# A change to a kernel

A Trainium2 kernel in raw Bass. Each change is traced through the code before it is run; then its result is given, and at the end why.

## The inputs

From the reference program:

~~~python
kernel_name = 'mk_xattn_ffn_d2_seqx_r4_b1fe95'
~~~

The reference program's inputs, by name, type and shape:

~~~text
x: float32 [4, 512, 256]
ctx_1024: float32 [4, 1024, 256]
mask_BxS2_bk0: bool [4, 1024]
L0_xattn_ln_x_g: float32 [256]
L0_xattn_ln_x_b: float32 [256]
L0_xattn_ln_l_g: float32 [256]
L0_xattn_ln_l_b: float32 [256]
L0_xattn_q_gamma: float32 [64]
L0_xattn_k_gamma: float32 [64]
L0_xattn_W_q: float32 [256, 256]
L0_xattn_W_kv: float32 [256, 512]
L0_xattn_W_out: float32 [256, 256]
L0_xattn_b_out: float32 [256]
L0_ffn_gate_w: float32 [16, 256]
L0_ffn_w_gate: float32 [16, 256, 128]
L0_ffn_w_up: float32 [16, 256, 128]
L0_ffn_w_down: float32 [16, 128, 256]
L0_ffn_ws_gate: float32 [256, 128]
L0_ffn_ws_up: float32 [256, 128]
L0_ffn_ws_down: float32 [128, 256]
L1_ffn_ln1_weight: float32 [256]
L1_ffn_ln1_bias: float32 [256]
L1_ffn_ln2_weight: float32 [256]
L1_ffn_ln2_bias: float32 [256]
L1_ffn_qkv_weight: float32 [384, 256]
L1_ffn_proj_weight: float32 [256, 256]
L1_ffn_router_weight: float32 [16, 256]
L1_ffn_moe_w1: float32 [16, 512, 256]
L1_ffn_moe_w2: float32 [16, 256, 512]
~~~

## The kernel

This version passes the check below. Parts that the changes do not touch are left out, as marked.

~~~python
from contextlib import ExitStack
import numpy as np
import concourse.bass as bass
from concourse import mybir
F32 = mybir.dt.float32
F32R = mybir.dt.float32r
F16 = mybir.dt.float16
I32 = mybir.dt.int32
U32 = mybir.dt.uint32
U8 = mybir.dt.uint8
ALU = mybir.AluOpType
ACT = mybir.ActivationFunctionType
AX = mybir.AxisListType
P = 128
B, S, D = 4, 512, 256
KC = D // P
TB = S // P
NT = B * TB
# ... lines 19 to 24 left out
E = 16
# ... lines 26 to 28 left out
NSLOT0 = (2 * NT * P + E * (P - 1)) // P
# ... lines 30 to 40 left out
ROWS = {"b_out": (0, D), "ln2_w": (D, D), "ln2_b": (2 * D, D), "gamma_q": (3 * D, DH0), "gamma_k": (3 * D + DH0, DH0)}
NROW = 3 * D + 2 * DH0
NSTEP = NT + 10
# ... lines 44 to 47 left out
def bc(ap, axis, n):
    a = ap.unsqueeze(axis)
    shape = list(a.shape)
    shape[axis] = n
    return a.broadcast_to(shape)
class BankRing:
    def __init__(self, banks, n, unit_done, evacuated):
        self.banks, self.n, self.unit_done, self.evac = banks, n, unit_done, evacuated
# ... lines 56 to 68 left out
    def wait_done(self, eng, key):
        eng.wait_ge(self.unit_done, self.done(key))
    def wait_evacuated(self, eng, key):
        eng.wait_ge(self.evacuated(key), self.unit[key] // self.n + 1)
def build(nc, a, out):
    ctx = ExitStack()
    with ctx:
        def sb(name, shape, dt=F32):
            return ctx.enter_context(nc.sbuf_tensor(name, shape, dt))
        def sem(name):
            return ctx.enter_context(nc.semaphore(name))
# ... lines 80 to 83 left out
        before = sb("before", [P, P], F16)
        ones16 = sb("ones16", [P, P], F16)
        iota = sb("iota", [P, P])
        token_id = sb("token_id", [P, NT])
# ... lines 88 to 91 left out
        mv = sb("mv", [P, 4, TB, 2])
        st = sb("st", [P, TB, 6])
        rstd = sb("rstd", [P, 4, TB])
        nwt = sb("nwt", [P, 2, 3, 48])
        lnt = sb("lnt", [P, 2, TB])
# ... lines 97 to 114 left out
        rrow = sb("rrow", [P, NT, 2])
        rtile = sb("rtile", [P, NT, 2])
        rowhot = sb("rowhot", [P, NT, 2, P], F16)
        tilehot = sb("tilehot", [P, NT, 2, 48], F16)
# ... lines 119 to 135 left out
        hT = place(at, "hT", [P, KC, NT * P])
# ... lines 137 to 142 left out
        hn = place(at, "hn", [P, 1, TB, D])
# ... lines 144 to 148 left out
        ctx_in = place(at, "ctx_in", [P, 2, TB, D])
        xn = place(at, "xn", [P, 2, TB, D])
# ... lines 151 to 185 left out
        un = place(at, "un", [P, B, D])
        uT = place(at, "uT", [P, KC, B * P])
# ... lines 188 to 191 left out
        dn = place(at, "dn", [P, B, D])
        dT = place(at, "dT", [P, KC, B * P])
        hid = place(at, "hid", [P, 2, B, D])
        l_n = place(at, "l_n", [P, B, D])
        lT = place(at, "lT", [P, KC, B * P])
# ... lines 197 to 221 left out
        y_rows = nc.dram_tensor("y_rows", (NSLOT0 * P, D), F32).ap()
        x_loaded = [sem(f"x_loaded{b}") for b in range(B)]
        ctx_loaded = [sem(f"ctx_loaded{i}") for i in range(2)]
        small_loaded = sem("small_loaded")
        wa_loaded = sem("wa_loaded")
        wb_loaded = sem("wb_loaded")
        consts_made = sem("consts_made")
        dve_step = sem("dve_step")
# ... lines 230 to 236 stand in the diff
        rkey_ready = sem("rkey_ready")
        rq_ready = sem("rq_ready")
        qdup_ready = sem("qdup_ready")
        qhi_ready = sem("qhi_ready")
        exp_consts_ready = sem("exp_consts_ready")
        pv_done = sem("pv_done")
        psums_added = sem("psums_added")
        attn_evacuated = sem("attn_evacuated")
        x_updated = sem("x_updated")
        hn_stored = sem("hn_stored")
        picks_ready = sem("picks_ready")
        rrow_ready = sem("rrow_ready")
        rowhot_ready = sem("rowhot_ready")
        out_stored = sem("out_stored")
# ... lines 251 to 257 stand in the diff
        gathered = [sem(f"gathered{i}") for i in range(NXG)]
        silu_ready = sem("silu_ready")
        y_stored = [sem(f"y_stored{i}") for i in range(3)]
        y_gathered = [sem(f"y_gathered{i}") for i in range(NYG)]
        combined = sem("combined")
        ctx_n_loaded = sem("ctx_n_loaded")
        ctx_t_loaded = sem("ctx_t_loaded")
# ... lines 265 to 271 left out
        l_stored = sem("l_stored")
# ... lines 273 to 283 left out
        ring = BankRing(ring_psum, NRING, unit_done, evacuated)
# ... lines 285 to 287 left out
        def row(name):
            o, n = ROWS[name]
            return rows[:, o:o + n]
# ... lines 291 to 297 left out
        for i in range(NSTEP):
# ... lines 299 to 304 left out
        ln_at = {k: i for i, k in enumerate(ln_order)}
# ... lines 306 to 309 left out
        def add_shared(pool, t):
            ring.wait_evacuated(pool, ("sy", t))
            pool.tensor_tensor(x[:, t, :], x[:, t, :], ysb[:, t % 2, :], ALU.add).then_inc(shared_added, 1)
        block = ctx.enter_context(nc.Block())
        @block.tensor
        def _(pe):
            def transposes(g):
                pe.wait_ge(ln_applied, ln_at[g] + 1)
                for k in range(KC):
                    bank = ring.take(pe, ("xT", g, k))
                    for t in range(TB):
                        last = pe.transpose(bank[:, t * P:(t + 1) * P], xn[:, g % 2, t, k * P:(k + 1) * P], ident[:, :])
                    last.then_inc(unit_done, 1)
            def projections(g):
                for k in range(KC):
                    ring.wait_evacuated(pe, ("xT", g, k))
# ... lines 326 to 395 left out
            def expert_norm_transposes(b):
                pe.wait_ge(ln_applied, ln_at["h", b] + 1)
                for k in range(KC):
                    bank = ring.take(pe, ("hT", b, k))
                    for t in range(TB):
                        last = pe.transpose(bank[:, t * P:(t + 1) * P], hn[:, 0, t, k * P:(k + 1) * P], ident[:, :])
                    last.then_inc(unit_done, 1)
            def router(b):
                for k in range(KC):
                    ring.wait_evacuated(pe, ("hT", b, k))
                bank = ring.take(pe, ("gate", b))
                for t in range(TB):
                    for k in range(KC):
                        last = pe.matmul(bank[:, t * E:(t + 1) * E], hT[:, k, (TB * b + t) * P:(TB * b + t + 1) * P],
# ... lines 410 to 459 left out
            def shared_up(t):
                bank = ring.take(pe, ("sgu", t))
                for k in range(KC):
                    last = pe.matmul(bank[:, 0:2 * M0], hT[:, k, t * P:(t + 1) * P], sh_gu[:, k, :],
# ... lines 464 to 480 left out
                if i >= 2:
                    shared_down(i - 2)
            def slot_sources(key, n):
                bank = ring.take(pe, key)
                for t in range(NT):
                    for k in range(2):
                        last = pe.matmul(bank[:, 0:n], rowhot[:, t, k, :], tilehot[:, t, k, 0:n],
# ... lines 488 to 494 stand in the diff
                pe.wait_ge(gathered[s % NXG], 16 * (s // NXG + 1))
                bank = ring.take(pe, ("xgT", s))
                for k in range(KC):
                    last = pe.transpose(bank[:, k * P:(k + 1) * P], xg[:, s % NXG, k * P:(k + 1) * P], ident[:, :])
                last.then_inc(unit_done, 1)
                expert[s] = pe.value_load(eslot_i[0:1, s:s + 1], min_val=0, max_val=E - 1)
# ... lines 501 to 518 left out
            for i in range(NSLOT0 + 3):
                if i < NSLOT0:
                    slot_turn(i)
                if 1 <= i <= NSLOT0:
                    slot_up(i - 1)
                if 2 <= i <= NSLOT0 + 1:
# ... lines 525 to 527 left out
            def turn_tokens(key, ln_key, src):
                pe.wait_ge(ln_applied, ln_at[ln_key] + 1)
                for k in range(KC):
                    bank = ring.take(pe, key + (k,))
                    for s in range(B):
                        last = pe.transpose(bank[:, s * P:(s + 1) * P], src[:, s, k * P:(k + 1) * P], ident[:, :])
                    last.then_inc(unit_done, 1)
            def context_scores(n):
                c, s = divmod(n, B)
                if s == 0:
                    for k in range(KC):
                        ring.wait_evacuated(pe, ("uT", c, k))
                for half in range(2):
                    bank = ring.take(pe, ("cs", n, half))
                    for k in range(KC):
                        last = pe.matmul(bank, uT[:, k, s * P:(s + 1) * P], ctx_t[:, k, s, half * 512:(half + 1) * 512],
# ... lines 544 to 562 left out
            def project_qkv(c):
                for k in range(KC):
                    ring.wait_evacuated(pe, ("dT", c, k))
                for s in range(B):
                    bank = ring.take(pe, ("qkv", c, s))
                    for k in range(KC):
                        last = pe.matmul(bank[:, 0:QKV], dT[:, k, s * P:(s + 1) * P], qkv_w[:, k, :],
# ... lines 570 to 578 left out
            def project_out(c):
                for k in range(KC):
                    ring.wait_evacuated(pe, ("oT", c, k))
                for i in range(2):
                    bank = ring.take(pe, ("po", c, i))
                    for t in range(2):
                        for k in range(KC):
                            last = pe.matmul(bank[:, t * D:(t + 1) * D], dT[:, k, (2 * i + t) * P:(2 * i + t + 1) * P],
                                             proj_w[:, k, :], start=(k == 0), stop=(k == KC - 1))
                    last.then_inc(unit_done, 1)
            def router2(c):
                for k in range(KC):
                    ring.wait_evacuated(pe, ("lT", c, k))
                bank = ring.take(pe, ("rt", c))
                for s in range(B):
                    for k in range(KC):
                        last = pe.matmul(bank[:, s * E:(s + 1) * E], lT[:, k, s * P:(s + 1) * P], router_w[:, k, :],
                                         start=(k == 0), stop=(k == KC - 1))
                last.then_inc(unit_done, 1)
            turn_tokens(("uT", 0), ("c", 0), un)
# ... lines 599 to 601 left out
            for i in range(NSTEP):
# ... lines 603 to 608 left out
                if i % B == 3 and i // B + 1 < TB:
                    turn_tokens(("uT", i // B + 1), ("c", i // B + 1), un)
                if i % B == 2 and 6 <= i < 6 + NT:
                    turn_tokens(("dT", (i - 6) // B), ("d", (i - 6) // B), dn)
# ... lines 613 to 618 left out
                if i % B == 3 and 11 <= i < 11 + NT:
                    turn_tokens(("lT", (i - 11) // B), ("l", (i - 11) // B), l_n)
# ... lines 621 to 665 left out
        def _(sp):
            for b in range(B):
                sp.dma_start(x[:, TB * b:TB * b + TB, :], a["x"][b].rearrange("(t p) d -> p t d", p=P)).then_inc(x_loaded[b], 16)
                if b == 0:
                    sp.dma_start(cols[:, :], a["cols"]).then_inc(small_loaded, 16)
                    sp.dma_start(rows[:, :], a["rows"]).then_inc(small_loaded, 16)
                    sp.dma_start(mask8[:, :], a["mask"]).then_inc(small_loaded, 16)
            def load_ctx(c):
                if c >= 2:
                    g = (c - 2) // 2 * 3 + (c - 2) % 2 + 1
                    sp.wait_ge(ln_applied, ln_at[g] + 1)
                sp.dma_start(ctx_in[:, c % 2, :, :],
# ... lines 678 to 686 left out
            for b in range(B):
# ... lines 688 to 690 left out
                sp.wait_ge(ln_applied, ln_at["h", b] + 1)
                sp.dma_start(h_rows[b * S:(b + 1) * S, :].rearrange("(t p) d -> p t d", p=P), hn[:, 0, :, :]).then_inc(hn_stored, 16)
# ... lines 693 to 699 left out
            for s in range(NSLOT0):
# ... lines 701 to 709 left out
            for c in range(TB):
# ... lines 711 to 713 left out
                sp.wait_ge(ln_applied, ln_at["l", c] + 1)
                sp.dma_start(l_rows.rearrange("(s c p) d -> p s c d", s=B, c=TB)[:, :, c, :], l_n[:, :, :]).then_inc(l_stored, 16)
# ... lines 716 to 727 left out
        def _(pool):
            count = [0]
            def link(ins):
                count[0] += 1
                ins.then_inc(pool_step, 1)
                pool.wait_ge(pool_step, count[0])
# ... lines 734 to 740 left out
            link(pool.memset(headsel[:, :], 1.0))
            link(pool.affine_select(out=headsel[:, 0:1], in_=headsel[:, 0:1], compare_op=ALU.is_gt, fill=0.0, base=DH0,
                                    pattern=[[0, 1]], channel_multiplier=-1))
            link(pool.affine_select(out=headsel[:, 1:2], in_=headsel[:, 1:2], compare_op=ALU.is_ge, fill=0.0, base=-DH0,
                                    pattern=[[0, 1]], channel_multiplier=1))
            link(pool.affine_select(out=before[:, :], in_=ones16[:, :], compare_op=ALU.is_gt, fill=0.0, base=0,
                                    pattern=[[1, P]], channel_multiplier=-1))
# ... lines 748 to 792 stand in the diff
                    ring.wait_done(pool, ("qT", b - 1, H0 - 1))
                for d in range(2):
                    last = pool.tensor_tensor(qdup[:, :, d, :], qn[:, :, :].rearrange("p t (h e) -> p (t h) e", h=H0),
                                              bc(rq[:, :], 2, DH0), ALU.mult)
                last.then_inc(qdup_ready, 1)
            def row_onehots(b):
                pool.wait_ge(rrow_ready, b + 1)
                for t in range(TB * b, TB * b + TB):
# ... lines 801 to 820 stand in the diff
                if t >= 2:
                    ring.wait_done(pool, ("smT", t - 2))
                pool.tensor_tensor(mid[:, t % 2, :], silu[:, t % 2, :], up[:, t % 2, :], ALU.mult).then_inc(shared_mid, 1)
                if t >= 2:
# ... lines 825 to 835 stand in the diff
                if s >= NXG:
                    ring.wait_done(pool, ("xgT", s - NXG))
                pool.indirect_dma_start(xg[:, s % NXG, :], None, h_rows,
                                        bass.IndirectOffsetOnAxis(ap=source[:, s:s + 1], axis=0)).then_inc(gathered[s % NXG], 16)
            for i in range(3):
                pool.wait_ge(y_stored[i], 16 * len(range(i, NSLOT0, 3)))
            def gather_results(n):
                if n >= NYG:
                    pool.wait_ge(combined, n - NYG + 1)
                for k in range(2):
                    pool.indirect_dma_start(yg[:, n % NYG, k, :], None, y_rows,
# ... lines 847 to 863 stand in the diff
                    pool.tensor_scalar(rowhot[:, t, k, :], iota[:, :], rrow[:, t, k:k + 1], None, ALU.is_equal)
                    last = pool.tensor_scalar(tilehot[:, t, k, :], iota[:, 0:NSLOT1], rtile[:, t, k:k + 1], token_id[:, t:t + 1],
                                              ALU.is_equal, ALU.mult)
            last.then_inc(hots2_ready, 1)
            pool.wait_ge(slots2_ready, 1)
            pool.wait_ge(l_stored, 16 * TB)
            for s in range(NSLOT1):
# ... lines 871 to 886 left out
        def _(act):
# ... lines 888 to 890 left out
            act.wait_ge(small_loaded, 48)
            act.wait_ge(exp_consts_ready, 1)
            def evac_turned(g):
                ring.wait_done(act, ("xT", g, 1))
# ... lines 895 to 897 left out
                act.activation(xnT[:, g % 2, 1, :], ring.bank(("xT", g, 1)), ACT.Identity, bias=col(n + "_b1"),
                               scale=col(n + "_g1")).then_inc(ring.evacuated(("xT", g, 1)), 1)
# ... lines 900 to 912 left out
            def copies(key, dst):
                ring.wait_done(act, key)
                act.activation(dst, ring.bank(key), ACT.Copy).then_inc(ring.evacuated(key), 1)
            def copies_part(key, dst, n):
                ring.wait_done(act, key)
                act.activation(dst, ring.bank(key)[:, 0:n], ACT.Copy).then_inc(ring.evacuated(key), 1)
# ... lines 919 to 948 left out
            def expert_norm_turned(b):
                for k in range(KC):
                    copies(("hT", b, k), hT[:, k, b * S:(b + 1) * S])
# ... lines 952 to 981 left out
            for i in range(NT + 2):
# ... lines 983 to 994 left out
                if i >= 2:
                    t = i - 2
                    if t >= 2:
                        act.wait_ge(shared_added, t - 1)
                    copies_part(("sy", t), ysb[:, t % 2, :], D)
            for i in range(NSLOT0 + 3):
                if 1 <= i <= NSLOT0:
                    s = i - 1
                    key = ("gu", s)
                    ring.wait_done(act, key)
                    if s >= 2:
                        ring.wait_evacuated(act, ("gu", s - 2))
                    act.activation(silu[:, s % 2, :], ring.bank(key)[:, 0:M0], ACT.Silu).then_inc(silu_ready, 1)
                if i >= 3:
                    s = i - 3
                    if s >= 3:
                        act.wait_ge(y_stored[s % 3], 16 * (s // 3))
                    copies_part(("y", s), ysb[:, s % 3, :], D)
            for k in range(KC):
                copies(("uT", 0, k), uT[:, k, :])
            for i in range(NSTEP):
                if i < NT:
                    if i >= 2:
                        ring.wait_done(act, ("cp", i - 2, 1))
                        if i >= 3:
                            act.wait_ge(x2_done, i - 2)
# ... lines 1021 to 1031 left out
                if phase == 3 and c + 1 < TB:
                    for k in range(KC):
                        ring.wait_done(act, ("cs", i, 1))
                        copies(("uT", c + 1, k), uT[:, k, :])
                if phase == 2 and 0 <= c - 1 < TB:
                    for k in range(KC):
                        key = ("dT", c - 1, k)
# ... lines 1039 to 1041 left out
                        act.activation(dT[:, k, :], ring.bank(key), ACT.Identity, bias=col(f"ln1_b{k}"),
# ... lines 1043 to 1052 left out
                if phase == 1 and 0 <= c - 2 < TB:
                    for k in range(KC):
                        copies(("oT", c - 2, k), dT[:, k, :])
                if phase == 3 and 0 <= c - 2 < TB:
                    for k in range(KC):
                        if c >= 3:
                            ring.wait_done(act, ("rt", c - 3))
                        copies(("lT", c - 2, k), lT[:, k, :])
# ... lines 1061 to 1080 left out
        def _(dve):
            count = [0]
            turn = [0]
            def link(ins):
                count[0] += 1
                ins.then_inc(dve_step, 1)
                dve.wait_ge(dve_step, count[0])
            def rsqrt(dst, var, n, scale, floor, add):
                v, t, y = (nwt[:, turn[0], i, 0:n] for i in range(3))
                turn[0] ^= 1
                link(dve.tensor_scalar(v, var, scale, floor, ALU.mult, ALU.add if add else ALU.max))
                link(dve.tensor_scalar(y.bitcast(I32), v.bitcast(I32), -0.5, RSQRT_SEED, ALU.mult, ALU.add))
                for i in range(3):
                    link(dve.tensor_tensor(t, y, y, ALU.mult))
                    link(dve.scalar_tensor_tensor(t, t, -0.5, v, ALU.mult, ALU.mult))
                    last = dve.scalar_tensor_tensor(dst if i == 2 else y, t, 1.5, y, ALU.add, ALU.mult)
# ... lines 1097 to 1106 stand in the diff
                    src = x[:, key[1]:NT:TB, :]
                elif isinstance(key, tuple):
                    src = x[:, TB * key[1]:TB * key[1] + TB, :]
                elif key % 3 == 0:
                    b = key // 3
                    dve.wait_ge(x_loaded[b], 16)
                    src = x[:, TB * b:TB * b + TB, :]
                else:
                    b, gg = divmod(key, 3)
                    dve.wait_ge(ctx_loaded[gg - 1], 16 * (b + 1))
                    src = ctx_in[:, gg - 1, :, :]
                for t in range(TB):
                    last = dve.bn_stats(st[:, t, :], src[:, t, :])
                link(last)
                for t in range(TB):
                    last = dve.bn_aggr(mv[:, i % 4, t, :], st[:, t, :])
                link(last)
                var, r = mv[:, i % 4, :, 1], rstd[:, i % 4, :]
                if isinstance(key, tuple) and key[0] == "d" or not isinstance(key, tuple) and key % 3 == 0:
                    link(rsqrt(r, var, TB, 1.0, 1e-5, True))
                    t = lnt[:, 0, :]
                    if isinstance(key, tuple):
                        dve.tensor_copy(hid_rstd[:, :], r)
# ... lines 1130 to 1138 stand in the diff
                n = "ln_l" if g % 3 == 0 else "ln_x"
                if g >= 2:
                    ring.wait_done(dve, ("v", g - 2, 1))
                dve.tensor_scalar(xnT[:, g % 2, 0, :], ring.bank(key), col(n + "_g0"), col(n + "_b0"),
                                  ALU.mult, ALU.add).then_inc(ring.evacuated(key), 1)
            def key_low(g):
                gg = g % 3
                span = slice(gg * S, (gg + 1) * S)
                for p in range(NPAIR):
                    bank = ring.bank(("kT", g, p))
                    dve.wait_ge(khi_ready, g * NPAIR + p + 1)
                    dve.tensor_tensor(kstack[DH0:P, 2 * p, span], bank[0:DH0, :],
                                      kstack[0:DH0, 2 * p, span].bitcast(F32), ALU.subtract)
                    dve.tensor_tensor(kstack[0:DH0, 2 * p + 1, span], bank[DH0:P, :],
                                      kstack[DH0:P, 2 * p + 1, span].bitcast(F32),
                                      ALU.subtract).then_inc(ring.evacuated(("kT", g, p)), 1)
            def key_norms(g):
# ... lines 1156 to 1160 left out
                ins = dve.tensor_copy(t, ring.bank(key)[:, 0:n])
                ins.then_inc(ring.evacuated(key), 1)
                ring.wait_evacuated(dve, key)
                dst = rkey[:, b % 2, gg * TB:(gg + 1) * TB, :].rearrange("p t h -> p (t h)")
                rsqrt(dst, t, n, 1.0 / DH0, 1e-16, False).then_inc(rkey_ready, 1)
            def query_norms(b):
# ... lines 1167 to 1170 left out
                rsqrt(rq[:, :], ssq[:, :], TB * H0, 1.0 / DH0, 1e-16, False).then_inc(rq_ready, 1)
            def query_low(b):
                for h in range(H0):
                    key = ("qT", b, h)
                    dve.wait_ge(qhi_ready, b * H0 + h + 1)
                    dve.scalar_tensor_tensor(qlo[:, h, :], ring.bank(key), gqk[:, 0:1], qhi[:, h, :].bitcast(F32),
                                             ALU.mult, ALU.subtract).then_inc(ring.evacuated(key), 1)
            def add_probs(b, p, j):
# ... lines 1179 to 1186 left out
                src = probs[:, n % 3, :, :].rearrange("p h q -> p (h q)")
                dst = psums[:, m % 2, :]
                if j == 0:
                    dve.tensor_copy(dst, src).then_inc(psums_added, 1)
                else:
                    dve.tensor_tensor(dst, dst, src, ALU.add).then_inc(psums_added, 1)
# ... lines 1193 to 1202 left out
            def add_attention(b):
                dve.wait_ge(bias_added, b + 1)
                for i in range(2):
                    key = ("wo", b, i)
                    ring.wait_done(dve, key)
                    xs = x[:, TB * b + 2 * i:TB * b + 2 * i + 2, :].rearrange("p t d -> p (t d)")
                    dve.tensor_tensor(xs, ring.bank(key), xs, ALU.add).then_inc(ring.evacuated(key), 1)
                for i in range(2):
                    ring.wait_evacuated(dve, ("wo", b, i))
            def choose(b):
# ... lines 1213 to 1228 left out
                link(dve.scalar_tensor_tensor(weight[:, ts, :], top8[:, :, 0:2], 2.5, bc(wtmp[:, :, 1], 2, 2), ALU.mult, ALU.mult))
                pick_experts(b)
            def pick_experts(b):
                ts = slice(TB * b, TB * b + TB)
                for k in range(2):
                    last = dve.tensor_tensor(pick[:, k, ts, :], bc(iota[:, 0:E], 1, TB), bc(idxf[:, :, k], 2, E), ALU.is_equal)
# ... lines 1235 to 1241 left out
            def place_choices(b):
# ... lines 1243 to 1246 left out
                for k in range(2):
                    tmp = ptmp[:, k * TB:(k + 1) * TB, :]
                    ins = dve.tensor_tensor(tmp, pick[:, k, ts, :], counted, ALU.mult)
                    if k == 1 and b < B - 1:
                        ins.then_inc(ring.evacuated(key), 1)
                        ring.wait_evacuated(dve, key)
                    else:
                        link(ins)
                    link(dve.tensor_reduce(rank[:, ts, k], tmp, AX.X, ALU.add))
                if b == B - 1:
                    dve.tensor_copy(etiles[:, 0, :], ring.bank(key)[:, TB * E:(TB + 1) * E]).then_inc(ring.evacuated(key), 1)
                link(dve.tensor_copy(rank_i[:, ts, :], rank[:, ts, :]))
                link(dve.tensor_scalar(part_i[:, ts, :], rank_i[:, ts, :], P - 1, None, ALU.bitwise_and))
                link(dve.tensor_copy(rrow[:, ts, :], part_i[:, ts, :]))
                link(dve.tensor_scalar(part_i[:, ts, :], rank_i[:, ts, :], P.bit_length() - 1, None, ALU.arith_shift_right))
# ... lines 1262 to 1268 stand in the diff
            link(dve.tensor_reduce(gbound[:, DH0:DH0 + 1], gbound[:, 0:DH0], AX.X, ALU.max, apply_absolute_value=True))
            link(dve.tensor_scalar(gbound[:, DH0 + 1:DH0 + 2], gbound[:, DH0:DH0 + 1], -(DH0 ** 0.5), 80.0, ALU.mult, ALU.add))
            link(dve.tensor_scalar(lbias[:, :], gbound[:, DH0 + 1:DH0 + 2], 0.0, None, ALU.min))
# ... lines 1272 to 1285 stand in the diff
                query_low(b)
# ... lines 1287 to 1294 stand in the diff
                    for j in range(KT0):
                        add_probs(b, p, j)
                        if j == 4 and p == 1:
                            normalize_attention(b, 0)
                        if j == 1 and p == 0 and b:
                            choose(b - 1)
                        if j == 7 and p == 1 and b:
# ... lines 1302 to 1308 stand in the diff
            link(dve.tensor_reduce(etiles[:, 1, :], ecmp[:, 0:E, :], AX.X, ALU.add))
            link(dve.tensor_tensor_scan(etiles[:, 2, :], etiles[:, 1, :], zero16[:, :], 0.0, ALU.add, ALU.add))
            link(dve.tensor_tensor(etiles[:, 0, :], etiles[:, 2, :], etiles[:, 1, :], ALU.subtract))
            for k in range(2):
                link(dve.tensor_tensor(ptmp[:, :, :], pick[:, k, :, :], bc(etiles[:, 0, :], 1, NT), ALU.mult))
# ... lines 1314 to 1323 stand in the diff
            dve.tensor_scalar(eslot_i[:, 0:NSLOT0], eslot[:, 0:NSLOT0], float(E - 1), None, ALU.min).then_inc(eslot_ready, 1)
            dve.tensor_tensor(slot_u[:, :, :], dest_f[:, :, :], rrow[:, :, :], ALU.add)
            ring.wait_done(dve, ("source", 0))
            dve.tensor_copy(source[:, 0:NSLOT0], ring.bank(("source", 0))[:, 0:NSLOT0]).then_inc(ring.evacuated(("source", 0)), 1)
            ring.wait_evacuated(dve, ("source", 0))
            link_to = dve.tensor_copy(eslot[:, 0:1], eslot_i[:, 0:1])
            link_to.then_inc(slots_ready, 1)
            def copy_out(key, dst, n):
                ring.wait_done(dve, key)
                dve.tensor_copy(dst, ring.bank(key)[:, 0:n]).then_inc(ring.evacuated(key), 1)
            for i in range(NSLOT0 + 3):
                if i < NSLOT0:
# ... lines 1336 to 1338 left out
                if 1 <= i <= NSLOT0:
# ... lines 1340 to 1346 left out
                if 2 <= i <= NSLOT0 + 1:
# ... lines 1348 to 1351 left out
            def combine(n):
                t = tile_of(n)
                dve.wait_ge(y_gathered[n % NYG], 32 * (n // NYG + 1))
                if n == 0:
                    dve.wait_ge(shared_added, NT)
                link(dve.scalar_tensor_tensor(x[:, t, :], yg[:, n % NYG, 0, :], weight[:, t, 0:1], x[:, t, :], ALU.mult, ALU.add))
                dve.scalar_tensor_tensor(x[:, t, :], yg[:, n % NYG, 1, :], weight[:, t, 1:2], x[:, t, :], ALU.mult,
                                         ALU.add).then_inc(combined, 1)
# ... lines 1360 to 1366 stand in the diff
                    for half in range(2):
                        ring.wait_evacuated(dve, ("cs", n - 2, half))
                for half in range(2):
                    ring.wait_done(dve, ("cs", n, half))
                    last = dve.tensor_reduce(cmax[:, n % 2, half:half + 1], ring.bank(("cs", n, half)), AX.X, ALU.max)
                link(last)
                link(dve.tensor_tensor(cmax[:, n % 2, 2:3], cmax[:, n % 2, 0:1], cmax[:, n % 2, 1:2], ALU.max))
# ... lines 1374 to 1383 left out
            def attend_scores(c):
# ... lines 1385 to 1388 left out
                for k in range(B):
                    n = B - k
                    q = qkv[:, k:B, 0:H1 * DH1].rearrange("p s (g r d) -> p s g r d", g=KV1, d=DH1)
                    key = bc(bc(qkv[:, k, H1 * DH1:(H1 + KV1) * DH1].rearrange("p (g d) -> p g d", d=DH1), 2, H1 // KV1), 1, n)
# ... lines 1393 to 1401 left out
                dve.tensor_tensor(att_d[:, :, :, :], att_s[:, :, :, :], bc(att_m[:, 0, :, :], 3, B), ALU.subtract).then_inc(att_diff, 1)
            def attend_values(c):
# ... lines 1404 to 1406 left out
                link(dve.tensor_tensor(att_e[:, :, :, :], att_e[:, :, :, :], bc(att_m[:, 1, :, :], 3, B), ALU.mult))
                if c:
                    ring.wait_done(dve, ("oT", c - 1, KC - 1))
                for k in range(B):
                    n = B - k
                    v = bc(qkv[:, k, (H1 + KV1) * DH1:QKV].rearrange("p (g d) -> p g d", d=DH1), 2, H1 // KV1)
                    dst = att_o if k == 0 else prod
                    for s in range(n):
                        last = dve.tensor_tensor(dst[:, s, :].rearrange("p (g r d) -> p g r d", g=KV1, d=DH1), v,
                                                 bc(att_e[:, k + s, :, k].rearrange("p (g r) -> p g r", g=KV1), 3, DH1), ALU.mult)
                    link(last)
                    if k:
                        last = dve.tensor_tensor(att_o[:, k:B, :], att_o[:, k:B, :], prod[:, 0:n, :], ALU.add)
                        if k < B - 1:
                            link(last)
                last.then_inc(att_done, 1)
            def start_hidden(c):
# ... lines 1424 to 1430 stand in the diff
                link(last)
            def add_hidden(c):
                dve.wait_ge(ln_applied, ln_at["d", c] + 1)
                dve.tensor_tensor(x[:, c:NT:TB, :], x[:, c:NT:TB, :], hid[:, c % 2, :, :], ALU.add).then_inc(x3_done, 1)
            def add_projection(c):
                for i in range(2):
                    key = ("po", c, i)
                    ring.wait_done(dve, key)
                    xs = hid[:, c % 2, 2 * i:2 * i + 2, :]
                    dve.tensor_tensor(xs, ring.bank(key).rearrange("p (t d) -> p t d", t=2), xs, ALU.add).then_inc(ring.evacuated(key), 1)
                for i in range(2):
                    ring.wait_evacuated(dve, ("po", c, i))
            def router_diff(c):
# ... lines 1444 to 1447 left out
                dve.tensor_tensor(rl[:, 0, :, :], logits, bc(rm[:, 0, :], 2, E), ALU.subtract).then_inc(ring.evacuated(key), 1)
                ring.wait_evacuated(dve, key)
                dve.tensor_copy(rm[:, 1, :], rm[:, 0, :]).then_inc(rl_diff, 1)
            def choose2(c):
# ... lines 1452 to 1455 left out
                link(dve.tensor_tensor(score[:, :, :], rl[:, 1, :, :], bc(rm[:, 1, :], 2, E), ALU.mult))
# ... lines 1457 to 1464 left out
                for k in range(2):
                    last = dve.tensor_tensor(pick[:, k, ts, :], bc(iota[:, 0:E], 1, B), bc(idxf[:, :, k], 2, E), ALU.is_equal)
                link(last)
                link(dve.tensor_tensor(chosen[:, ts, :], pick[:, 0, ts, :], pick[:, 1, ts, :], ALU.add))
            for i in range(NSTEP):
# ... lines 1470 to 1474 left out
                if 1 <= i <= NT:
                    if i >= 3:
                        ring.wait_done(dve, ("co", i - 3))
                    copy_out(("cp", i - 1, 1), cprobT[:, (i - 1) % 2, 512:1024], 512)
                if 2 <= i <= NT + 1:
                    add_context(i - 2)
                if phase == 2 and c + 1 < TB:
# ... lines 1482 to 1497 stand in the diff
                if phase == 0 and 0 <= c - 3 < TB:
                    choose2(c - 3)
            for t in range(NT):
                last = dve.tensor_tensor(earlier[:, t + 1, :], earlier[:, t, :], chosen[:, t, :], ALU.add)
                if t < NT - 1:
                    link(last)
            last.then_inc(picks2_ready, 1)
# ... lines 1505 to 1511 left out
            for k in range(2):
                link(dve.tensor_tensor(ptmp[:, :, :], pick[:, k, :, :], bc(iota[:, 0:E], 1, NT), ALU.mult))
# ... lines 1514 to 1517 left out
            link(dve.tensor_copy(rrow[:, :, :], part_i[:, :, :]))
            link(dve.tensor_scalar(part_i[:, :, :], rank_i[:, :, :], P.bit_length() - 1, None, ALU.arith_shift_right))
            link(dve.tensor_copy(rtile[:, :, :], part_i[:, :, :]))
            link(dve.scalar_tensor_tensor(rtile[:, :, :], dest_f[:, :, :], float(RT1), rtile[:, :, :], ALU.mult, ALU.add))
            link(dve.scalar_tensor_tensor(rtile[:, :, :], keep[:, :, :], -1000.0, rtile[:, :, :], ALU.mult, ALU.add))
            dve.tensor_scalar(rtile[:, :, :], rtile[:, :, :], 1000.0, None, ALU.add).then_inc(places2_ready, 1)
            dve.wait_ge(places2_ready, 1)
            for t in range(DVE_HOTS):
                for k in range(2):
                    dve.tensor_scalar(rowhot[:, t, k, :], iota[:, :], rrow[:, t, k:k + 1], None, ALU.is_equal)
                    last = dve.tensor_scalar(tilehot[:, t, k, :], iota[:, 0:NSLOT1], rtile[:, t, k:k + 1], token_id[:, t:t + 1],
                                             ALU.is_equal, ALU.mult)
# ... lines 1530 to 1593 left out
def kernel(**inputs):
# ... lines 1595 to 1598 left out
    a = {n: nc.dram_tensor(f"in_{n}", v.shape, mybir.dt.from_np(v.dtype), kind="ExternalInput").ap() for n, v in arrays.items()}
    out = nc.dram_tensor("out", (B, S, D), F32, kind="ExternalOutput").ap()
# ... lines 1601 to 1603 left out
~~~

## The check

Each version is built for the chip and then run in the instruction-level simulator with its race detector on. The run must end, and the outputs must be finite and agree with the reference within bounds. A version can fail by a data race, a semaphore race, a deadlock, NaN or inf, wrong values, a read of memory that it has not written, or a refusal by the build. The simulator fills memory that was never written with NaN and refuses most reads of bytes that still belong to an earlier tile. The race detector takes semaphore waits and drains, with what follows from them, as order. Queue order serves between TensorE's matmuls and transposes, except in the row-tile case below; on another engine it does not order a compute instruction's write after an earlier compute instruction's read, whatever the distance. It also counts as data races, when nothing orders them, two engines on one PSUM bank and 32-partition quadrant, reads included; two matmuls from different row tiles of one tiling mode into one bank and quadrant; and two Pool instructions in which different Q7 cores both read or both write the same 16 partitions, the cores being counted from each operand's start partition. A wait on an engine's compute instruction covers its earlier compute instructions. Most reads of SBUF or PSUM bytes last written under another tensor's name are refused, padding included.

## Change 1, to the kernel above

~~~diff
--- before.py
+++ after.py
@@ -230,7 +230,6 @@
         pool_step = sem("pool_step")
         unit_done = sem("unit_done")
         evacuated = [sem(f"evacuated{i}") for i in range(NRING)]
-        stats_ready = sem("stats_ready")
         ln_applied = sem("ln_applied")
         bias_added = sem("bias_added")
         khi_ready = sem("khi_ready")
@@ -251,7 +250,6 @@
         e_loaded = sem("e_loaded")
         shared_mid = sem("shared_mid")
         shared_added = sem("shared_added")
-        tiles_placed = sem("tiles_placed")
         tilehot_ready = sem("tilehot_ready")
         eslot_ready = sem("eslot_ready")
         slots_ready = sem("slots_ready")
@@ -488,7 +486,7 @@
                                          start=(t == 0 and k == 0), stop=(t == NT - 1 and k == 1))
                 last.then_inc(unit_done, 1)
             pe.wait_ge(rowhot_ready, B)
-            pe.wait_ge(tilehot_ready, 2)
+            pe.wait_ge(tilehot_ready, 1)
             slot_sources(("source", 0), NSLOT0)
             expert = {}
             def slot_turn(s):
@@ -748,45 +746,11 @@
             pool.iota(iota[:, :], pattern=[[1, P]], base=0, channel_multiplier=0, allow_small_or_imprecise_dtypes=True)
             pool.iota(token_id[:, :], pattern=[[P, NT]], base=0, channel_multiplier=1, allow_small_or_imprecise_dtypes=True)
             pool.iota(thresholds[:, :], pattern=[[P, E]], base=0, channel_multiplier=0, allow_small_or_imprecise_dtypes=True).then_inc(consts_made, 1)
-            def apply_norm(key):
-                i = ln_at[key]
-                pool.wait_ge(stats_ready, i + 1)
-                if isinstance(key, tuple) and key[0] != "h":
-                    kind, c = key
-                    src = hid[:, c % 2, :, :] if kind == "l" else x[:, c:NT:TB, :]
-                    dst = {"c": un, "d": dn, "l": l_n}[kind]
-                    if key == ("c", 0):
-                        ring.wait_done(pool, ("y", NSLOT0 - 1))
-                    if c:
-                        ring.wait_done(pool, ({"c": "uT", "d": "dT", "l": "lT"}[kind], c - 1, KC - 1))
-                        if kind == "l":
-                            pool.wait_ge(l_stored, 16 * c)
-                elif isinstance(key, tuple):
-                    b = key[1]
-                    src, dst = x[:, TB * b:TB * b + TB, :], hn[:, 0, :, :]
-                    if b >= 1:
-                        pool.wait_ge(hn_stored, 16 * b)
-                        ring.wait_done(pool, ("hT", b - 1, 1))
-                else:
-                    g = key
-                    if g >= 2:
-                        ring.wait_done(pool, ("xT", g - 2, 1))
-                    dst = xn[:, g % 2, :, :]
-                    src = x[:, TB * (g // 3):TB * (g // 3) + TB, :] if g % 3 == 0 else ctx_in[:, (g % 3 - 1), :, :]
-                for t in range(TB):
-                    last = pool.tensor_scalar(dst[:, t, :], src[:, t, :], mv[:, i % 4, t, 0:1], rstd[:, i % 4, t:t + 1],
-                                              ALU.subtract, ALU.mult)
-                if isinstance(key, tuple) and key[0] == "l":
-                    link(last)
-                    link(pool.tensor_tensor(dst[:, :, :], dst[:, :, :], bc(row("ln2_w"), 1, B), ALU.mult))
-                    last = pool.tensor_tensor(dst[:, :, :], dst[:, :, :], bc(row("ln2_b"), 1, B), ALU.add)
-                last.then_inc(ln_applied, 1)
-                if not isinstance(key, tuple) and key % 3 == 0:
-                    b = key // 3
-                    pool.wait_ge(ln_applied, i + 1)
-                    pool.wait_ge(small_loaded, 48)
-                    xs = x[:, TB * b:TB * b + TB, :]
-                    pool.tensor_tensor(xs, xs, bc(row("b_out"), 1, TB), ALU.add).then_inc(bias_added, 1)
+            def add_bias(b):
+                pool.wait_ge(ln_applied, ln_at[3 * b] + 1)
+                pool.wait_ge(small_loaded, 48)
+                xs = x[:, TB * b:TB * b + TB, :]
+                pool.tensor_tensor(xs, xs, bc(row("b_out"), 1, TB), ALU.add).then_inc(bias_added, 1)
             def queries_twice(b):
                 pool.wait_ge(rq_ready, b + 1)
                 if b:
@@ -801,20 +765,14 @@
                     for k in range(2):
                         last = pool.tensor_scalar(rowhot[:, t, k, :], iota[:, :], rrow[:, t, k:k + 1], None, ALU.is_equal)
                 last.then_inc(rowhot_ready, 1)
-            apply_norm(0)
-            apply_norm(1)
+            add_bias(0)
             for b in range(B):
                 queries_twice(b)
-                apply_norm(3 * b + 2)
                 if b + 1 < B:
-                    apply_norm(3 * b + 3)
-                    apply_norm(3 * b + 4)
+                    add_bias(b + 1)
                 if b:
                     row_onehots(b - 1)
-                apply_norm(("h", b))
             for t in range(NT):
-                if t == 10:
-                    row_onehots(B - 1)
                 ring.wait_evacuated(pool, ("sgu", t))
                 if t == 0:
                     ring.wait_done(pool, ("wo", B - 1, 1))
@@ -825,11 +783,6 @@
                     add_shared(pool, t - 2)
             for t in (NT - 2, NT - 1):
                 add_shared(pool, t)
-            pool.wait_ge(tiles_placed, 1)
-            for t in range(NT):
-                last = pool.tensor_scalar(tilehot[:, t, 1, 0:NSLOT0], iota[:, 0:NSLOT0], rtile[:, t, 1:2], token_id[:, t:t + 1],
-                                          ALU.is_equal, ALU.mult)
-            last.then_inc(tilehot_ready, 1)
             pool.wait_ge(slots_ready, 1)
             pool.wait_ge(hn_stored, 16 * B)
             for s in range(NSLOT0):
@@ -847,17 +800,8 @@
                                             bass.IndirectOffsetOnAxis(ap=slot_u[:, tile_of(n), k:k + 1], axis=0)).then_inc(y_gathered[n % NYG], 16)
             for n in range(B):
                 gather_results(n)
-            apply_norm(("c", 0))
-            for i in range(NSTEP):
-                if i % B == 1 and i // B + 1 < TB:
-                    for n in range(B * (i // B + 1), B * (i // B + 2)):
-                        gather_results(n)
-                if i % B == 2 and i // B + 1 < TB:
-                    apply_norm(("c", i // B + 1))
-                if i % B == 1 and 5 <= i < 5 + NT:
-                    apply_norm(("d", (i - 5) // B))
-                if i % B == 2 and 10 <= i:
-                    apply_norm(("l", (i - 10) // B))
+            for n in range(B, NT):
+                gather_results(n)
             pool.wait_ge(places2_ready, 1)
             for t in range(DVE_HOTS, NT):
                 for k in range(2):
@@ -1097,10 +1041,8 @@
                     if i < 2:
                         link(last)
                 return last
-            def norm_stats(key):
+            def normalize(key):
                 i = ln_at[key]
-                if i >= 4:
-                    dve.wait_ge(ln_applied, i - 3)
                 if isinstance(key, tuple) and key[0] == "l":
                     src = hid[:, key[1] % 2, :, :]
                 elif isinstance(key, tuple) and key[0] != "h":
@@ -1130,9 +1072,41 @@
                     link(dve.tensor_tensor(t, r, r, ALU.mult))
                     link(dve.tensor_tensor(t, t, var, ALU.mult))
                     link(rsqrt(lnt[:, 1, :], t, TB, 1.0, 1e-5, True))
-                    dve.tensor_tensor(r, r, lnt[:, 1, :], ALU.mult).then_inc(stats_ready, 1)
+                    link(dve.tensor_tensor(r, r, lnt[:, 1, :], ALU.mult))
                 else:
-                    rsqrt(r, var, TB, 1.0, 1e-5, True).then_inc(stats_ready, 1)
+                    link(rsqrt(r, var, TB, 1.0, 1e-5, True))
+                kind = key[0] if isinstance(key, tuple) else "a"
+                if kind == "a":
+                    if key >= 2:
+                        ring.wait_done(dve, ("xT", key - 2, 1))
+                    dst = xn[:, key % 2, :, :]
+                elif kind == "h":
+                    dst = hn[:, 0, :, :]
+                    if key[1]:
+                        dve.wait_ge(hn_stored, 16 * key[1])
+                        ring.wait_done(dve, ("hT", key[1] - 1, 1))
+                else:
+                    c = key[1]
+                    dst = {"c": un, "d": dn, "l": l_n}[kind]
+                    if key == ("c", 0):
+                        ring.wait_done(dve, ("y", NSLOT0 - 1))
+                    if c:
+                        ring.wait_done(dve, ({"c": "uT", "d": "dT", "l": "lT"}[kind], c - 1, KC - 1))
+                        if kind == "l":
+                            dve.wait_ge(l_stored, 16 * c)
+                for t in range(TB):
+                    if kind == "l":
+                        dve.scalar_tensor_tensor(dst[:, t, :], src[:, t, :], mv[:, i % 4, t, 0:1], row("ln2_w"), ALU.subtract, ALU.mult)
+                    else:
+                        last = dve.tensor_scalar(dst[:, t, :], src[:, t, :], mv[:, i % 4, t, 0:1], rstd[:, i % 4, t:t + 1],
+                                                 ALU.subtract, ALU.mult)
+                if kind == "l":
+                    turned = dve.tensor_copy(lnt[:, 0, :], lnt[:, 1, :])
+                    link(turned)
+                    for t in range(TB):
+                        last = dve.scalar_tensor_tensor(dst[:, t, :], dst[:, t, :], rstd[:, i % 4, t:t + 1], row("ln2_b"),
+                                                        ALU.mult, ALU.add)
+                last.then_inc(ln_applied, 1)
             def evac_turned(g):
                 key = ("xT", g, 0)
                 ring.wait_done(dve, key)
@@ -1262,7 +1236,7 @@
                 dve.tensor_copy(rtile[:, ts, :], part_i[:, ts, :]).then_inc(rrow_ready, 1)
             dve.wait_ge(small_loaded, 48)
             dve.wait_ge(consts_made, 1)
-            norm_stats(0)
+            normalize(0)
             link(dve.tensor_tensor(gqk[:, :], col("gamma_q"), col("gamma_k"), ALU.mult))
             link(dve.tensor_scalar(gqk[:, :], gqk[:, :], DH0 ** -0.5, None, ALU.mult))
             link(dve.tensor_tensor(gbound[:, 0:DH0], row("gamma_q"), row("gamma_k"), ALU.mult))
@@ -1272,14 +1246,14 @@
             flat = mbias[:, :, :].rearrange("p b t -> p (b t)")
             link(dve.tensor_scalar(flat, mask8[:, :].bitcast(U8), BIG, -BIG, ALU.mult, ALU.add))
             dve.tensor_scalar(flat, flat, lbias[:, 0:1], None, ALU.add).then_inc(exp_consts_ready, 1)
-            norm_stats(1)
+            normalize(1)
             evac_turned(0)
             for b in range(B):
                 g = 3 * b
                 evac_turned(g + 1)
                 key_low(g)
                 query_norms(b)
-                norm_stats(g + 2)
+                normalize(g + 2)
                 evac_turned(g + 2)
                 key_norms(g)
                 key_low(g + 1)
@@ -1287,8 +1261,8 @@
                 key_norms(g + 1)
                 key_low(g + 2)
                 if b + 1 < B:
-                    norm_stats(g + 3)
-                    norm_stats(g + 4)
+                    normalize(g + 3)
+                    normalize(g + 4)
                     evac_turned(g + 3)
                 key_norms(g + 2)
                 for p in range(NPAIR):
@@ -1302,7 +1276,7 @@
                             place_choices(b - 1)
                 normalize_attention(b, 1)
                 add_attention(b)
-                norm_stats(("h", b))
+                normalize(("h", b))
             choose(B - 1)
             place_choices(B - 1)
             link(dve.tensor_tensor(ecmp[:, 0:E, :], bc(etiles[:, 0, :], 2, E), bc(thresholds[:, :], 1, E), ALU.is_gt))
@@ -1314,10 +1288,16 @@
                 link(dve.tensor_reduce(dest_f[:, :, k], ptmp[:, :, :], AX.X, ALU.add))
             link(dve.tensor_tensor(rtile[:, :, :], rtile[:, :, :], dest_f[:, :, :], ALU.add))
             ins = dve.tensor_scalar(dest_f[:, :, :], rtile[:, :, :], float(P), None, ALU.mult)
-            ins.then_inc(tiles_placed, 1)
+            link(ins)
+            row_b = B - 1
+            for t in range(TB * row_b, NT):
+                for k in range(2):
+                    last = dve.tensor_scalar(rowhot[:, t, k, :], iota[:, :], rrow[:, t, k:k + 1], None, ALU.is_equal)
+            last.then_inc(rowhot_ready, 1)
             for t in range(NT):
-                last = dve.tensor_scalar(tilehot[:, t, 0, 0:NSLOT0], iota[:, 0:NSLOT0], rtile[:, t, 0:1], token_id[:, t:t + 1],
-                                         ALU.is_equal, ALU.mult)
+                for k in range(2):
+                    last = dve.tensor_scalar(tilehot[:, t, k, 0:NSLOT0], iota[:, 0:NSLOT0], rtile[:, t, k:k + 1],
+                                             token_id[:, t:t + 1], ALU.is_equal, ALU.mult)
             last.then_inc(tilehot_ready, 1)
             link(dve.tensor_tensor(ecmp[:, 0:NSLOT0, :], bc(etiles[:, 2, :], 1, NSLOT0), bc(iota[:, 0:NSLOT0], 2, E), ALU.is_le))
             link(dve.tensor_reduce(eslot[:, 0:NSLOT0], ecmp[:, 0:NSLOT0, :], AX.X, ALU.add))
@@ -1360,7 +1340,7 @@
             for n in range(B):
                 combine(n)
             dve.wait_ge(combined, B)
-            norm_stats(("c", 0))
+            normalize(("c", 0))
             link(dve.memset(att_s[:, :, :, :], -BIG))
             def context_max(n):
                 if n >= 2:
@@ -1424,7 +1404,6 @@
                 i = ln_at["d", c]
                 if c >= 2:
                     dve.wait_ge(ln_applied, ln_at["l", c - 2] + 1)
-                dve.wait_ge(stats_ready, i + 1)
                 for s in range(B):
                     last = dve.tensor_scalar(hid[:, c % 2, s, :], x[:, c + s * TB, :], mv[:, i % 4, s, 0:1], hid_rstd[:, s:s + 1],
                                              ALU.subtract, ALU.mult)
@@ -1482,16 +1461,16 @@
                     for n in range(B * (c + 1), B * (c + 2)):
                         combine(n)
                     dve.wait_ge(combined, B * (c + 2))
-                    norm_stats(("c", c + 1))
+                    normalize(("c", c + 1))
                 if phase == 1 and 0 <= c - 1 < TB:
-                    norm_stats(("d", c - 1))
+                    normalize(("d", c - 1))
                     start_hidden(c - 1)
                 if phase == 3 and 0 <= c - 1 < TB:
                     attend_scores(c - 1)
                 if phase == 0 and 0 <= c - 2 < TB:
                     attend_values(c - 2)
                 if phase == 2 and 0 <= c - 2 < TB:
-                    norm_stats(("l", c - 2))
+                    normalize(("l", c - 2))
                 if phase == 3 and 0 <= c - 2 < TB:
                     router_diff(c - 2)
                     add_hidden(c - 2)
~~~

### Trace

1. Hunks in the diff's order.
 - `stats_ready` and `tiles_placed` are dropped.
 - PE waits for `tilehot_ready` 1 instead of 2.
 - Pool loses `apply_norm` and keeps only `add_bias` (x, `ln_applied`, `bias_added`).
 - Pool's main order becomes `add_bias`, `queries_twice` and `row_onehots(0..2)`. `row_onehots(B - 1)` and the k = 1 half of `tilehot` go.
 - Pool issues all `gather_results` in a row (yg, `combined`, `y_gathered`).
 - DVE's `norm_stats` becomes `normalize`, which also writes xn, hn, un, dn and l_n and increments `ln_applied`.
 - DVE makes the last four tiles of `rowhot` and all of `tilehot`.
 - `start_hidden` loses its `stats_ready` wait. The call sites are renamed.

2. Order of `ln_applied`. Waiters use `ln_at[key] + 1`, so DVE must increment in the old Pool order. Old Pool: 0, 1, then per b: 3b+2, 3b+3, 3b+4, ("h", b). DVE: `normalize(0)`, `normalize(1)`, then g+2, g+3, g+4, ("h", b). For b = 3, both give 11 then ("h", 3). In the step loop the old Pool had i = 2 c1, 5 d0, 6 c2, 9 d1, 10 c3 then l0, 13 d2, 14 l1, 17 d3, 18 l2, and 22 l3. DVE: phase 2 gives ("c", c+1) and afterwards ("l", c-2), phase 1 gives ("d", c-1); at i = 10, c = 2: c3 then l0; at i = 22, c = 5: l3. The sequences agree, and only DVE increments now.

3. Statistics read by the new apply. Is `rstd` or `mv` read before it lands? `link(last)` follows the `bn_aggr` loop, and both branches now end in `link(...)`, one of them `link(rsqrt(r, var, ...))`. Each link waits on `dve_step`, which covers earlier DVE instructions. The Trainium skill warns that DVE's DRAIN does not protect a same-engine read-after-write; here a semaphore does.

 `if i >= 4: wait ln_applied, i - 3` is gone. Slot i % 4 is rewritten by normalization i+4, but the `link(last)` after `bn_stats` in i+1 already waits past every read of normalization i. The `nwt`, `st` and `lnt` buffers are likewise between links.

4. The "l" path. First loop: `(src - mean) * ln2_w` into l_n, unlinked. Then `turned` copies lnt[:, 1] to lnt[:, 0] and is linked. Does that order the first loop before the second, which reads dst? A wait on an engine's compute instruction covers its earlier compute instructions, so yes. lnt[:, 1] was first written in `normalize(0)` through `rsqrt(lnt[:, 1, :], ...)`, so it holds no unwritten bytes. The second loop gives `dst * rstd + ln2_b`, and the product is the same affine as before apart from rounding. `row(...)` is [P, D] and matches `dst[:, t, :]`; `small_loaded` 48 was awaited at DVE's start. All operands are SBUF from partition 0 with F32 pointer scalars, so the quadrant hazard does not arise. `last` is rebound in the second loop before `then_inc`.

5. Write-after-read on the destinations.
 - xn: `ring.wait_done(dve, ("xT", key - 2, 1))` covers PE's reads.
 - hn: `hn_stored` 16·b and hT(b-1).
 - un, dn: the corresponding turned units of c-1.
 - l_n: lT(c-1) plus `l_stored` 16·c.
 - ctx_in: SP reloads after `ln_applied`, whose instruction now follows both `bn_stats` and the apply on DVE.
 
 un at c = 0 still waits for y 46. Could Pool work still touch bytes under un? DVE has waited `shared_added` 16 and `y_gathered` in `combine(0..3)`; those gathers follow Pool's `y_stored` waits. The placement offsets are left out, but Pool, ACT and the stores of the slot phase are all behind those waits.

6. Does blocking DVE close a cycle? `normalize(2)` needs xT 0; DVE has already done `key_low(0)`, whose kT units follow it. `normalize(3)` and `normalize(4)` need xT 1 and xT 2; `key_low(1)` and `key_low(2)` came first. `normalize(("h", b))` needs hT(b-1); `choose(b - 1)` ran earlier in iteration b on gate(b-1), which PE makes after hT(b-1). `hn_stored` depends on SP, whose printed wait is on `ln_at["h", b-1]`, already incremented.

 In the step loop: c(c+1) at i = 4c+2 needs uT(c), turned by PE at i = 4c-1. d(c) at 4c+5 needs dT(c-1), consumed by `attend_scores(c-1)` at 4c+3. l(c) at 4c+10 needs lT(c-1), which fed `router_diff(c-1)` at 4c+7. None waits on later DVE work.

7. x. `add_bias(b)` writes x after `ln_at[3 * b] + 1`, past all DVE reads in `normalize(3b)`; `add_attention` waits for `bias_added` b+1, and its `wait_evacuated` puts the sums before `normalize(("h", b))`. Pool's `add_shared(t)` can now begin without its own ("h", 3). Does it overwrite x[:, t] while DVE still normalizes? It needs sy(t), which comes from hT of tile t. hT is turned only after `ln_applied` of that block, so the read is first. `add_hidden` waits for `ln_at["d", c] + 1`. `start_hidden(c)` waits for l(c-2) before overwriting hid.

8. `start_hidden` without `stats_ready`. hid_rstd is copied from r before r is multiplied, and the following links cover it, including the new `link` on the multiply. mv slot i % 4 is current. Closed.

9. One-hots. `rowhot` tiles 12–15 by DVE: rrow was linked in `place_choices(3)`, and iota came with `consts_made`. Pool gives `rowhot_ready` 3 increments (b = 1, 2, 3 call `row_onehots(0..2)`), DVE one. PE waits for 4, the total. Could different increments meet it? Only all four together can, so neither producer can be missing. `tilehot_ready` gets exactly one increment, after 32 writes; PE waits for 1. `link(ins)` precedes them, and rtile's final sum is linked. NSLOT0 = 6128 // 128 = 47, within 48. tilehot needs iota and token_id, both Pool iotas no later than the `consts_made` instruction.

10. The later rewrite of rowhot and rrow by DVE follows `ring.wait_done(dve, ("source", 0))`, and PE's `rowhot_ready` wait puts Pool's rrow reads before that. Pool's slot gathers still wait for `slots_ready`, so `tiles_placed` leaves nothing uncovered in the printed lines.

11. Gathers in a row. Gather n ≥ NYG waits for `combined` n-NYG+1, so a slot is refilled only after its reader; slots not yet used are filled after all `y_stored`. Pool blocks there, but DVE needs nothing further from Pool except these gathers until `places2_ready`, which DVE itself raises. `combine(n)` in phase 2 therefore advances, and the Pool loop drains.

12. Forecast: no fault follows from the printed lines. The riskiest new access is the second "l" pass reading l_n in place after unlinked writes; `link(turned)` closes it. The remaining doubt is the omitted placement lines and a mixed-engine `rowhot_ready`, which the full count of 4 closes. The version is expected to pass.

Verdict before the run: it passes the check (chance of passing: 88 in 100).

### Result

The version failed with a data race.

~~~text
RaceCondition: Single-core race (core 0)
WRITE(ysb_120) without proper synchronization with prior op READ(ysb_120) which is Pool instruction #85, but this WRITE is only synchronized with Pool instructions through #84.
Prior Instruction I-5824 :  PL TensorTensor wait:S[evacuated0]>=64 out=[dt.float32@x_res_set+3584:[[4096, 128], [1, 256]]] in=[dt.float32@x_res_set+3584:[[4096, 128], [1, 256]], dt.float32@ysb_120_set:[[768, 128], [1, 256]]] op=AluOpType.add  update:S[shared_added]++1
Current Instruction I-7485 : ACT Activation wait:S[unit_done]>=391 out=[dt.float32@ysb_120_set:[[768, 128], [1, 256]]] in=[dt.float32@ring_psum_set:[[3072, 128], [1, 256]], 0, 1, 0] func=ActivationFunctionType.Copy  update:S[evacuated0]++1
~~~

## Trying a fix

The ACT `Copy` writes slot 0 of `ysb` while Pool #85 may still read it. That add's output offset, 3584 = 14·256, makes it `add_shared(14)`. ACT's last wait, `shared_added` 14 before sy(15), covers adds 0 to 13, hence "through #84". The write is the copy for ("y", 0), which skips the `y_stored` wait because s < 3. Before the change, Pool's `tilehot_ready` increment, for the k = 1 half of `tilehot`, followed all adds, and PE's wait for 2 carried that order through source to y. Moving that half to DVE and waiting for 1 cut it; step 10 missed this. The gathers do not restore it, since Pool issues them without waiting for the adds. ACT must await all NT adds before its first y copy. That also covers `add_shared(15)` and ("y", 1), and keeps the one-hots on DVE.

~~~diff
--- before.py
+++ after.py
@@ -954,4 +954,6 @@
                     if s >= 3:
                         act.wait_ge(y_stored[s % 3], 16 * (s // 3))
+                    if s == 0:
+                        act.wait_ge(shared_added, NT)
                     copies_part(("y", s), ysb[:, s % 3, :], D)
             for k in range(KC):
~~~

`shared_added` gets exactly 16 increments, so the wait counts every one and orders both slots that the shared adds read before ACT reuses them. Adds 14 and 15 need only sy evacuations that ACT issued earlier, so no cycle closes. The printed chains for `silu`, `mid` and `x` run through PE or through `combine(0)`. What remains is a second race in the later phase or in a left-out line that the first one hid; that keeps the odds below certainty. Chance of passing: 82 in 100.

The patched version passed the check.

The run confirms the cure in the simulator; it was not run on a chip. No wait on `shared_mid` is printed, so the chains through PE that the try calls printed for `silu` and `mid` rest on left-out lines. "ACT must await all NT adds before its first y copy" is too strong: ("y", 0) needs 15 adds, and the sixteenth is needed only before ("y", 1). So the patch also orders `add_shared(15)` before that first copy, which the race does not need. A `shared_added` wait on PE before `slot_sources` would be another place.

## Why change 1 failed

An access on one engine is ordered before another engine's write only where semaphore waits or drains, with what follows from them, cover it. Before the change, Pool's only increment of `tilehot_ready` (DVE gave the other), counted in PE's wait for 2, protected `ysb`.

The Trainium skill's GPSIMD page says that consecutive Pool instructions are no barrier between Q7 cores. The gather, transposes and matmuls in between make a real overwrite unlikely.

The trace in hindsight. Step 10 went wrong: "`tiles_placed` leaves nothing uncovered in the printed lines." For `tiles_placed` it checked only what Pool waited for, and did not ask what Pool's own increment of `tilehot_ready` had told others about Pool. No step visited `ysb`, which appears in no hunk. Step 1 listed "PE waits for `tilehot_ready` 1 instead of 2", but step 9 recounted it only for the new producer.

The printed code had the evidence: slots `t % 2` and `s % 3` of one buffer, and `act.wait_ge(shared_added, t - 1)` ending at 14 of 16 adds. In ACT's slot loop the waits are `y_stored`, `ring.wait_done` and `ring.wait_evacuated(act, ("gu", s - 2))`, none of them on `shared_added`.

Step 5 put DVE's `shared_added` wait to use for un, but that wait lies in `combine`, after the slot phase, too late for ACT's first y copy. Step 12's "no fault follows from the printed lines" is false for the same reason, and its list of remaining doubts left this one out. Step 9's total of 4 for `rowhot_ready` holds.

To carry over. When an engine's increment of a semaphore is removed, or a wait no longer counts it, list every earlier access of that engine which the wait also covered, and look for another wait or drain that orders it before each buffer is reused, including buffers the diff never names. Do not count a later DMA issued from Pool as proof that Pool's earlier compute has finished, unless a wait for that compute or an explicit drain on Pool comes before the DMA is issued.
